# A change to a kernel

A Trainium2 kernel in raw Bass. Each change is traced through the code before it is run; then its result is given, and at the end why.

## The inputs

From the reference program:

~~~python
kernel_name = 'mk_adaln_d1_jaxref_r8_e7a46e'
~~~

The reference program's inputs, by name, type and shape:

~~~text
L0_attn_x: float32 [4, 512, 256]
L0_attn_wq: float32 [2048, 256]
L0_attn_wk: float32 [2048, 256]
L0_attn_wv: float32 [2048, 256]
L0_attn_wo: float32 [256, 2048]
L0_attn_q_norm_w: float32 [128]
L0_attn_k_norm_w: float32 [128]
L0_attn_rope_cos: float32 [256, 64]
L0_attn_rope_sin: float32 [256, 64]
L0_ffn_gate_weight: float32 [64, 256]
L0_ffn_Wg: float32 [64, 176, 256]
L0_ffn_Wu: float32 [64, 176, 256]
L0_ffn_Wd: float32 [64, 256, 176]
L0_ffn_Sg: float32 [352, 256]
L0_ffn_Su: float32 [352, 256]
L0_ffn_Sd: float32 [256, 352]
L0_c: float32 [4, 256]
L0_wmod: float32 [256, 1536]
~~~

## The kernel

This version passes the check below. Parts that the changes do not touch are left out, as marked.

~~~python
from contextlib import ExitStack
import concourse.bass as bass
from concourse import mybir
F32 = mybir.dt.float32
I32 = mybir.dt.int32
U32 = mybir.dt.uint32
F32R = mybir.dt.float32r
ALU = mybir.AluOpType
ACT = mybir.ActivationFunctionType
X = mybir.AxisListType.X
P = 128
B, T, D = 4, 512, 256
TT = T // P
NT = B * TT
NTOK = B * T
KC = D // P
H, DH = 16, 128
CAP = 50.0
E, M = 64, 176
MC = 88
MS = 352
K, NG, GS, TG = 6, 8, 8, 3
# ... lines 23 to 29 left out
SIDE = 12
STEPS = 58
RW = 322
TOK = D + E
NACC = 2
# ... lines 35 to 42 stand in the diff
        def sb(name, shape, dt=F32):
            return ctx.enter_context(nc.sbuf_tensor(name, shape, dt))
        def sem(name):
            return ctx.enter_context(nc.semaphore(name))
        ps = ctx.enter_context(nc.psum_tensor("ps", [P, 8, 512], F32))
        h2_d = nc.dram_tensor("h2_rows", (NTOK, D), F32, kind="Internal").ap()
        buf_d = nc.dram_tensor("slot_rows", (E * C, RW), F32, kind="Internal").ap()
        h2t_d = nc.dram_tensor("h2_transposed", (B, P, KC * T), F32, kind="Internal").ap()
        acc_d = [nc.dram_tensor(f"acc{a}", (NTOK, D), F32, kind="Internal").ap() for a in range(NACC)]
        o95_d = nc.dram_tensor("last_rows", (E, D), F32, kind="Internal").ap()
        xs = sb("xs", [P, NT, D])
        rows = sb("rows", [P, B, 4, D])
        modt = sb("modt", [P, 4, B])
        w95 = sb("w95", [P, NT, E])
# ... lines 57 to 61 left out
        warena = sb("warena", [P, KC * H * 3 * DH])
        wq = warena[:].rearrange("p (k h c) -> p k h c", k=KC, h=H)
# ... lines 64 to 70 left out
        hth = sb("hth", [P, KC, T], F32R)
        htl = sb("htl", [P, KC, T], F32R)
        wh = sb("wh", [P, KC, 3 * DH], F32R)
        wl = sb("wl", [P, KC, 3 * DH], F32R)
        xn = sb("xn", [P, TT, D])
        qt = sb("qt", [P, T])
        kt = sb("kt", [P, T])
        prob = sb("prob", [P, PW])
        vx = sb("vx", [P, 4 * TT * (DH + 1)])
# ... lines 80 to 82 left out
        sq = part(TT * 2 * DH).rearrange("p (i c d) -> p i c d", i=TT, c=2)
        qn = part(TT * DH).rearrange("p (i d) -> p i d", i=TT)
        kr = part(TT * DH).rearrange("p (i d) -> p i d", i=TT)
        on = part(TT * DH).rearrange("p (i d) -> p i d", i=TT)
        ot = part(T)
# ... lines 88 to 91 left out
        def again(shape, dt=F32):
# ... lines 93 to 97 left out
            assert rat[0] <= 8704
# ... lines 99 to 105 left out
        h2s = again([KC, T])
        hit = again([K, E])
        slotm = again([TT, E])
# ... lines 109 to 117 left out
        eif = again([TT * K])
        slotf = again([TT * K])
        sloti = again([TT * K], I32)
# ... lines 121 to 133 left out
        sc = sb("sc", [P, KC, B])
        bst = sb("bst", [P, TT, 6])
        mv = sb("mv", [P, TT, 2])
        rstd = sb("rstd", [P, TT])
# ... lines 138 to 150 stand in the diff
        xgt = qt[:, 0:2 * KC * C].rearrange("p (u k c) -> p u k c", u=2, k=KC)
        gact = kt[0:C, 0:2 * M].rearrange("p (u m) -> p u m", u=2)
        xnf = xn[:].rearrange("p i d -> p (i d)")
# ... lines 154 to 160 stand in the diff
        selr = sb("selr", [P, TT, E], F32R)
        sel = selr[:].bitcast(F32)
        carr = sb("carr", [P, E], F32R)
        iota8 = sb("iota8", [P, NG])
        iotae = sb("iotae", [P, E])
        iota96 = sb("iota96", [P, E])
        iotat = sb("iotat", [P, NT], I32)
        iotat1 = sb("iotat1", [P, NT])
        zrow = sb("zrow", [P, D])
        names = """ld_x0 ld_wq0 ld_x ld_c ld_wmod ld_small ld_wqkv ld_wo ld_gate ld_sh consts fills zeros tables
            silu_c scb_rdy modt_ps rows_ps modt_sb rows_sb clamp cb_rdy g_rdy
            wh_rdy wl_rdy h_full h_high stats aggr var_eps rstd_rdy xn_rdy hmod xt_ps ht_rdy h2t_out h2_out logit_ps
# ... lines 173 to 179 stand in the diff
        xg_in = [sem(f"xg_in{i}") for i in range(XR)]
        w_in = [sem(f"w_in{i}") for i in range(RING)]
        ys = [sem(f"ys{a}") for a in range(NACC)]
        o95s = [sem(f"o95s{i}") for i in range(RING)]
# ... lines 184 to 187 left out
        def cnt(b, n):
            return b * H + (n + 1)
        def head(n):
            return n % H if isinstance(n, int) else n
        def some(count):
            return not (isinstance(count, int) and count <= 0)
        def has_before(b):
            return not (isinstance(b, int) and b == 0)
        def is_last(b):
            return isinstance(b, int) and b == B - 1
        def ln1(b):
            return 0 if isinstance(b, int) and b == 0 else 2 * b - 1
        def ln2(b):
            return 2 * B - 1 if is_last(b) else 2 * b + 2
# ... lines 202 to 204 left out
        def sbank(b):
            return 6 if is_last(b) else SB
        @block.sync
        def _(sp):
# ... lines 209 to 216 left out
            sp.dma_start(xs[:, TT:NT, :], xr[:, TT:NT, :]).then_inc(s["ld_x"], 16)
# ... lines 218 to 225 left out
            sp.wait_ge(s["zeros"], 1)
            for a in range(NACC):
                sp.dma_start(acc_d[a].rearrange("(i p) d -> p i d", p=P),
                             zrow[:].unsqueeze(1).to_broadcast([P, NT, D])).then_inc(s["tables"], 16)
            h2_rows = h2_d.rearrange("(b i p) d -> p b i d", b=B, p=P)
            sp.wait_ge(s["tabw"], 16 * BLANK)
            sp.sem_inc(s["tab_free"], 1)
            with sp.Fori(0, B - 1) as b:
                sp.wait_ge(s["hmod"], 2 * b + 2)
                sp.dma_start(h2_rows[:, bass.ds(b, 1)].squeeze(1), pay[:, :, 0:D]).then_inc(s["h2_out"], 16)
                sp.wait_ge(s["h2s_rdy"], b + 1)
# ... lines 237 to 249 stand in the diff
            sp.dma_start(h2t_d[B - 1], h2s.rearrange("p k t -> p (k t)")).then_inc(s["h2t_out"], 16)
            sp.wait_ge(s["h2t_out"], 16 * B)
            sp.dma_start(h2t[:, B - 1].rearrange("p k t -> p (k t)"), h2t_d[B - 1]).then_inc(s["ld_sh3"], 16)
            sp.wait_ge(s["last_gat"], 16)
            sp.wait_ge(s["tables"], 16 * (1 + NACC))
            sp.wait_ge(s["tabw"], 16 * (NT * K + BLANK))
            sp.dma_start(buf_d.rearrange("(e s) c -> e s c", e=E)[:, C - 1, :], lrow[:]).then_inc(s["last_out"], 16)
            sp.wait_ge(s["last_out"], 16)
# ... lines 258 to 262 left out
            def rows_in(base, u):
                sp.wait_ge(ys[u % NACC], (base + (u - RING + NACC - u % NACC)) * (16 // NACC))
# ... lines 265 to 271 left out
            def sp_period(base, u):
                first = isinstance(base, int) and base == 0
                last = isinstance(base, int) and base == E - XR
                if not (last and u >= XR - RING):
                    gate_up(base, u)
                if not (first and u < 2):
# ... lines 278 to 280 left out
                if not (first and u < RING) and not (last and u >= XR - RING):
# ... lines 282 to 284 left out
            with sp.Fori(1, E // XR - 1) as r:
# ... lines 286 to 294 left out
            for a in range(NACC):
                sp.wait_ge(ys[a], 16 * (E // NACC))
            for b in range(B):
                for a in range(NACC):
                    sp.dma_start(accs[a][:, b * TT:(b + 1) * TT], acc_d[a][b * T:(b + 1) * T].rearrange("(i p) d -> p i d", p=P)).then_inc(acc_in[b], 16)
            for b in range(B):
                sp.wait_ge(s["cmb"], b + 1)
                sp.dma_start(out[b * T:(b + 1) * T].rearrange("(i p) d -> p i d", p=P), xs[:, b * TT:(b + 1) * TT, :]).then_inc(s["outd"], 16)
            sp.wait_ge(s["outd"], 16 * B)
            sp.wait_ge(s["h2_out"], 16 * B)
        @block.gpsimd
        def _(pool):
            def hold(c):
                pool.tensor_tensor(holdp[:, c:c + 1], neghalf[:, 0:1], neghalf[:, 0:1], ALU.mult)
# ... lines 309 to 323 left out
            pool.iota(iotae[:], pattern=[[1, E]], base=0, channel_multiplier=0, allow_small_or_imprecise_dtypes=True).then_inc(s["consts"], 1)
            pool.iota(iota96[:], pattern=[[C, E]], base=0, channel_multiplier=0, allow_small_or_imprecise_dtypes=True).then_inc(s["consts"], 1)
            pool.iota(iotat[:], pattern=[[P, NT]], base=0, channel_multiplier=1, allow_small_or_imprecise_dtypes=True).then_inc(s["consts"], 1)
            pool.iota(iotat1[:], pattern=[[P, NT]], base=1, channel_multiplier=1, allow_small_or_imprecise_dtypes=True).then_inc(s["consts"], 1)
# ... lines 328 to 333 left out
            def norms(b, n):
                pool.wait_ge(s["ss_rdy"], cnt(b, n))
                hold(2)
                pool.tensor_scalar(rtmp[:], ss[:], 1.0 / DH, 1e-6, ALU.mult, ALU.add).then_inc(s["r_tmp"], 1)
                pool.wait_ge(s["r_tmp"], cnt(b, n))
                pool.tensor_tensor(rn[:, bass.ds(head(n), 1), :].squeeze(1), rtmp[:], neghalf[:], ALU.pow).then_inc(s["r_rdy"], 1)
            def mask(b, n):
                pool.wait_ge(s["expd"], cnt(b, n))
                hold(0 if not isinstance(n, int) or n % 2 else 4)
# ... lines 343 to 348 left out
            def table(ks):
                for i, k in ks:
                    pool.indirect_dma_start(buf_d, bass.IndirectOffsetOnAxis(ap=sloti[:, i * K + k:i * K + k + 1], axis=0),
                                            pay[:, i, :], None, bounds_check=E * C - 1, oob_is_err=False).then_inc(s["tabw"], 16)
            ik = [(i, k) for i in range(TT) for k in range(K)]
            def period(b, p):
                static = isinstance(p, int)
                mask(b, p)
                if static and p == 1 and has_before(b):
                    ln_rstd(ln2(b - 1))
# ... lines 359 to 374 stand in the diff
            for p in range(2):
                period(0, p)
            with pool.Fori(2, SIDE) as p:
                period(0, p)
            pool.wait_ge(s["carry"], 3)
            pool.wait_ge(s["tables"], 16 * (1 + NACC))
            with pool.Fori(0, B - 1) as b:
                for p in range(SIDE, H):
                    period(b, p)
                for p in range(SIDE):
                    period(b + 1, p)
            for p in range(SIDE, H):
                period(B - 1, p)
            ln_rstd(ln2(B - 1))
            for i in range(TT // 2):
                pool.wait_ge(s["slot_rdy"], TT * (B - 1) + i + 1)
                table(ik[i * K:(i + 1) * K])
            pool.wait_ge(s["lastp_rdy"], 1)
            pool.wait_ge(s["h2_out"], 16 * B)
            pool.wait_ge(s["lrow_rdy"], 2)
            pool.indirect_dma_start(lrow[:, 0:D], None, h2_d, bass.IndirectOffsetOnAxis(ap=lidx[:, 0:1], axis=0),
                                    bounds_check=NTOK - 1, oob_is_err=False).then_inc(s["last_gat"], 16)
            for i in range(TT // 2, TT):
                pool.wait_ge(s["slot_rdy"], TT * (B - 1) + i + 1)
                table(ik[i * K:(i + 1) * K])
            for e in range(E):
                pool.wait_ge(xg_in[e % XR], 16 * (e // XR + 1))
                pool.wait_ge(s["orow_rdy"], e + 1)
                if e >= NACC:
                    pool.wait_ge(ys[e % NACC], 16 * (e // NACC))
                pool.indirect_dma_start(acc_d[e % NACC], bass.IndirectOffsetOnAxis(ap=xg[0:C, e % XR, TOK:TOK + 1].bitcast(I32), axis=0),
                                        orow[0:C, e % RING, :], None, bounds_check=NTOK - 1, oob_is_err=False,
                                        compute_op=ALU.add).then_inc(ys[e % NACC], 16)
        @block.scalar
        def _(a):
            act_ = nc.scalar.activation
            a.wait_ge(s["ld_c"], 16)
            act_(sc[:], cts[:], ACT.Silu).then_inc(s["silu_c"], 1)
            a.wait_ge(s["silu_c"], 1)
            a.wait_ge(s["modt_ps"], 1)
            act_(modt[:].rearrange("p j b -> p (j b)"), ps[:, 0, 0:4 * B], ACT.Tanh).then_inc(s["modt_sb"], 1)
            a.wait_ge(s["modt_sb"], 1)
            act_(modt[:].rearrange("p j b -> p (j b)"), ps[:, 0, 0:4 * B], ACT.Copy).then_inc(s["modt_sb"], 1)
            def take(b, n):
                a.wait_ge(s["qkv_rdy"], cnt(b, n))
                if some(cnt(b, n - 1)):
                    a.wait_ge(s["ss_rdy"], cnt(b, n - 1))
                act_(sq, ps[:, 0:TT, 0:2 * DH].rearrange("p i (c d) -> p i c d", c=2), ACT.Square).then_inc(s["squared"], 1)
                act_(kr, ps[:, 0:TT, DH:2 * DH], ACT.Copy).then_inc(s["k_copied"], 1)
# ... lines 424 to 429 stand in the diff
                act_(wh[:], wq[:, :, bass.ds(head(n), 1), :].squeeze(2), ACT.Copy).then_inc(s["wh_rdy"], 1)
            def cap(b, n):
                for q, (j, w) in ((1, (0, 512)), (2, (1, 384)), (2, (3, 128)), (3, (2, 256))):
                    a.wait_ge(s["s_rdy"], 3 * cnt(b, n) + (q - 3))
                    act_(prob[:, OFF[j]:OFF[j] + w], sflat[:, OFF[j]:OFF[j] + w], ACT.Tanh,
                         scale=rn[:, bass.ds(head(n), 1), TT + j:TT + j + 1].squeeze(1)).then_inc(s["capped"], 1)
            def exps(b, n):
                a.wait_ge(s["capped"], 4 * cnt(b, n))
                act_(prob[:, 0:1280], prob[:, 0:1280], ACT.Exp, scale=CAP).then_inc(s["expd"], 1)
            def out_t(b, n):
                a.wait_ge(s["ot_ps"], cnt(b, n))
                act_(ot, ps[:, 7, :], ACT.Copy).then_inc(s["ot_rdy"], 1)
            def h2_static(b):
                a.wait_ge(s["xt_ps"], ln2(b) + 1)
                act_(h2s, ps[:, sbank(b):sbank(b) + KC, :], ACT.Copy).then_inc(s["h2s_rdy"], 1)
            def route_exp(b):
                a.wait_ge(s["soft"], b + 1)
                for i in range(TT):
                    ins = act_(lg[:, i, :], ps[:, sbank(b), i * E:(i + 1) * E], ACT.Exp, bias=mx[:, i:i + 1], accum_out=rs[:, i:i + 1])
                ins.then_inc(s["rt_exp"], 1)
            def route_probs(b):
                a.wait_ge(s["sum_inv"], b + 1)
                for i in range(TT):
                    ins = act_(pay[:, i, D:TOK], lg[:, i, :], ACT.Copy, scale=rs[:, i:i + 1])
                ins.then_inc(s["probs"], 1)
            def period(b, p):
                static = isinstance(p, int)
# ... lines 457 to 460 left out
                if isinstance(p, int) and p == 3 and has_before(b):
                    h2_static(b - 1)
                if isinstance(p, int) and p == 4 and has_before(b):
# ... lines 464 to 469 stand in the diff
                    a.wait_ge(s["h2t_out"], 16 * b)
                if static and p == 5 and has_before(b):
# ... lines 472 to 477 stand in the diff
            weights_high(0, 2)
            a.wait_ge(s["ld_wqkv"], 16)
            for p in range(2):
                period(0, p)
            with a.Fori(2, SIDE) as p:
                period(0, p)
            with a.Fori(0, B - 1) as b:
                for p in range(SIDE, H):
                    period(b, p)
                for p in range(SIDE):
                    period(b + 1, p)
            for p in range(SIDE, H):
                period(B - 1, p)
            def shared_silu(j):
                mw = MSC[j % 3][1]
                a.wait_ge(s["sg_ps"], j + 1)
                if j >= 2:
                    a.wait_ge(s["sa_rdy"], j - 1)
                act_(sg[0:mw, j % 2, :], ps[0:mw, 2 * (j % 2), :], ACT.Silu).then_inc(s["sg_act"], 1)
# ... lines 497 to 501 left out
            act_(warm[:], neghalf[:, 0:1], ACT.Exp)
# ... lines 503 to 507 left out
            def e_xgt(e, base):
                a.wait_ge(s["tr1_ps"], base + e + 1)
                act_(xgt[:, e % 2], ps[:, 0, 0:KC * C].rearrange("p (k c) -> p k c", k=KC), ACT.Copy).then_inc(s["xgt_rdy"], 1)
            def e_silu(e, base):
                a.wait_ge(s["gu_ps"], base + e + 1)
                act_(gact[:, e % 2], ps[0:C, 1 + e % 2, 0:M], ACT.Silu).then_inc(s["gact_rdy"], 1)
            def e_orow(e, base):
                a.wait_ge(s["dn_ps"], base + e + 1)
                if isinstance(base, int):
                    if e >= RING:
                        a.wait_ge(ys[e % NACC], 16 * ((e - RING) // NACC + 1))
                        a.wait_ge(o95s[e % RING], 16 * (e // RING))
                else:
                    a.wait_ge(ys[e % NACC], (base + e - RING + NACC - e % NACC) * (16 // NACC))
                    a.wait_ge(o95s[e % RING], (base + e - e % RING) * (16 // RING))
                act_(orow[:, e % RING, :], ps[0:C, 4 + e % 2, 0:D], ACT.Copy,
                     scale=xg[0:C, e % XR, bass.ds(D + (base + e), 1)]).then_inc(s["orow_rdy"], 1)
            def e_period(e, base):
                if e == 0 and isinstance(base, int):
                    e_xgt(0, 0)
                if not (isinstance(base, int) and base + e + 1 >= E):
                    e_xgt(e + 1, base)
                e_silu(e, base)
                if not (isinstance(base, int) and base + e < 2):
                    e_orow(e - 2, base) if e >= 2 or isinstance(base, int) else e_orow(e - 2 + XR, base - XR)
            for e in range(XR):
                e_period(e, 0)
            with a.Fori(1, E // XR - 1) as r:
# ... lines 536 to 542 left out
        def _(v):
            tt, ts, cp = nc.vector.tensor_tensor, nc.vector.tensor_scalar, nc.vector.tensor_copy
# ... lines 545 to 553 left out
            def ln_norm(l, b):
                v.wait_ge(s["aggr"], TT * (l + 1))
                v.wait_ge(s["rstd_rdy"], l + 1)
                for i in range(TT):
                    ts(xn[:, i, :], xs[:, bass.ds(b * TT + i, 1), :].squeeze(1), mv[:, i, 0:1], rstd[:, i:i + 1],
                       ALU.subtract, ALU.mult).then_inc(s["xn_rdy"], 1)
            def h_modulated(b):
                v.wait_ge(s["xt_ps"], ln1(b) + 1)
# ... lines 562 to 570 stand in the diff
                v.wait_ge(s["wh_rdy"], cnt(b, n))
                tt(wl[:], wq[:, :, bass.ds(head(n), 1), :].squeeze(2), wh[:].bitcast(F32), ALU.subtract).then_inc(s["wl_rdy"], 1)
            def x_attended(b):
                v.wait_ge(s["y_added"], cnt(b, H - 1))
                tt(yacc, yacc, rows[:, bass.ds(b, 1), 0:1, :].squeeze(1).to_broadcast([P, TT, D]), ALU.mult).then_inc(s["x2_rdy"], 1)
# ... lines 576 to 580 left out
            def h2_scaled(b):
                v.wait_ge(s["aggr"], TT * (ln2(b) + 1))
                hold(6)
                for i in range(TT):
                    nc.vector.scalar_tensor_tensor(out=xn[:, i, :], in0=xs[:, bass.ds(b * TT + i, 1), :].squeeze(1), scalar=mv[:, i, 0:1],
                                                   in1=rows[:, bass.ds(b, 1), 2:3, :].squeeze(1).squeeze(1), op0=ALU.subtract, op1=ALU.mult).then_inc(s["xn_rdy"], 1)
            def h2_modulated(b):
                v.wait_ge(s["xn_rdy"], TT * (ln2(b) + 1))
                v.wait_ge(s["rstd_rdy"], ln2(b) + 1)
                v.wait_ge(s["tables"], 16 * (1 + NACC))
                v.wait_ge(s["tab_free"], b + 1)
                hold(7)
                for i in range(TT):
                    ins = nc.vector.scalar_tensor_tensor(out=pay[:, i, 0:D], in0=xn[:, i, :], scalar=rstd[:, i:i + 1],
                                                         in1=rows[:, bass.ds(b, 1), 1:2, :].squeeze(1).squeeze(1), op0=ALU.mult, op1=ALU.add)
                ins.then_inc(s["hmod"], 2)
            v.wait_ge(s["silu_c"], 1)
            for k in range(KC):
                cp(scb[:, k], sc[:, k].unsqueeze(2).to_broadcast([P, B, P])).then_inc(s["scb_rdy"], 1)
            def rows_out(b):
                v.wait_ge(s["rows_ps"], b + 1)
                bk = 4 + 2 * (b % 2)
                cp(rows[:, b], ps[:, bk:bk + 2, :].rearrange("p a (u d) -> p (a u) d", d=D)).then_inc(s["rows_sb"], 1)
# ... lines 604 to 608 left out
            def q_scale(b, n):
                v.wait_ge(s["r_rdy"], cnt(b, n))
                v.wait_ge(s["v_copied"], cnt(b, n))
                tt(qn, ps[:, 0:TT, 0:DH], rn[:, bass.ds(head(n), 1), 0:TT].squeeze(1).unsqueeze(2).to_broadcast([P, TT, DH]), ALU.mult).then_inc(s["q_scaled"], 1)
            def qk_t(b, n):
                v.wait_ge(s["qt_ps"], cnt(b, n))
                cp(qt[:], ps[:, 2, :]).then_inc(s["qt_rdy"], 1)
                v.wait_ge(s["kt_ps"], cnt(b, n))
                ts(kt[:], ps[:, 3, :], g[:, bass.ds(head(n), 1)], None, ALU.mult).then_inc(s["kt_rdy"], 1)
            def y_add(b, n):
                v.wait_ge(s["y_rdy"], cnt(b, n))
                if isinstance(n, int) and n == 0:
                    cp(yacc, yps).then_inc(s["y_added"], 1)
# ... lines 622 to 624 left out
            def o_norm(b, n):
                v.wait_ge(s["o_rdy"], cnt(b, n))
                o3 = ps[:, 7, 0:3 * (DH + 1)].rearrange("p (i d) -> p i d", i=3)
                nc.vector.reciprocal(rden[:, 0:3], o3[:, :, DH]).then_inc(s["den_rdy"], 1)
                nc.vector.reciprocal(rden[:, 3:4], ps[:, 6, 256 + DH:257 + DH]).then_inc(s["den_rdy"], 1)
                v.wait_ge(s["den_rdy"], 2 * cnt(b, n))
                tt(on[:, 0:3, :], o3[:, :, 0:DH], rden[:, 0:3].unsqueeze(2).to_broadcast([P, 3, DH]), ALU.mult).then_inc(s["o_normed"], 1)
                ts(on[:, 3, :], ps[:, 6, 256:256 + DH], rden[:, 3:4], None, ALU.mult).then_inc(s["o_normed"], 1)
            def shared_mul(j):
                mw = MSC[j % 3][1]
                v.wait_ge(s["sg_act"], j + 1)
                if j >= NACT:
                    v.wait_ge(s["sdn_ps"], 2 * ((j - NACT) // 3 + 1))
                tt(acts[0:mw, j % NACT, :], ps[0:mw, 2 * (j % 2) + 1, :], sg[0:mw, j % 2, :], ALU.mult).then_inc(s["sa_rdy"], 1)
            rt = [0]
            def step(b, ins, wait=True):
                rt[0] += 1
                ins.then_inc(s["rt"], 1)
                if wait:
                    v.wait_ge(s["rt"], STEPS * b + rt[0])
            def e3(ap, n):
                return ap.unsqueeze(2).to_broadcast([P, TT, n])
            def max8(b, v8, src, keep):
                hold(2)
                for i in range(TT):
                    step(b, nc.vector.max(v8[:, i, :], src[:, i, :]), i == TT - 1)
                step(b, nc.vector.memset(v8[:, :, keep:8], -1.0))
            def taken(b, c, out, v8, src):
                hold(c)
                for i in range(TT):
                    step(b, nc.vector.match_replace(out[:, i, :], v8[:, i, :], src[:, i, :], -1.0), i == TT - 1)
            def route_soft(b):
                rt[0] = 0
                v.wait_ge(s["logit_ps"], b + 1)
                nc.vector.tensor_reduce(mx, ps[:, sbank(b), 0:TT * E].rearrange("p (i e) -> p i e", i=TT), X, ALU.max, negate=True).then_inc(s["soft"], 1)
            def route_groups(b):
                v.wait_ge(s["rt_exp"], b + 1)
                step(b, nc.vector.tensor_reduce(gsc.rearrange("p i n -> p (i n)"), lg.rearrange("p i (n c) -> p (i n) c", n=NG), X, ALU.max))
# ... lines 663 to 665 left out
                step(b, nc.vector.scalar_tensor_tensor(out=tmp.rearrange("p i (n c) -> p (i n) c", n=NG),
                                                       in0=gm.rearrange("p i n -> p (i n)").unsqueeze(2).to_broadcast([P, TT * NG, GS]), scalar=0.0,
                                                       in1=lg.rearrange("p i (n c) -> p (i n) c", n=NG), op0=ALU.is_lt, op1=ALU.mult))
            def route_experts(b):
                max8(b, w8, tmp, K)
                taken(b, 5, left, w8, tmp)
                ts(selr[:], left, 0.0, None, ALU.is_lt).then_inc(s["sel_rdy"], 1)
            def route_counts(b):
                hold(3)
                for i in range(TT):
                    step(b, nc.vector.max_index(ei[:, i, :], w8[:, i, :], tmp[:, i, :]), i == TT - 1)
                step(b, cp(eif.rearrange("p (i k) -> p i k", i=TT), ei[:, :, 0:K]))
                step(b, cp(pay[:, :, TOK].bitcast(I32), iotat[:, bass.ds(b * TT, TT)]), False)
            def route_slots(b):
                v.wait_ge(s["sel_rdy"], b + 1)
                v.wait_ge(s["pos_rdy"], b + 1)
                posv = ps[:, sbank(b), 0:TT * E].rearrange("p (i e) -> p i e", e=E)
                step(b, ts(over, posv, float(C - 1), SKIP, ALU.is_ge, ALU.mult))
                tt(slotm, posv, iota96[:].unsqueeze(1).to_broadcast([P, TT, E]), ALU.add).then_inc(s["pos_used"], 1)
                v.wait_ge(s["pos_used"], b + 1)
# ... lines 686 to 708 stand in the diff
                nc.vector.scalar_tensor_tensor(out=gate_rows, in0=gate_rows, scalar=-1.0, in1=gate_rows, op0=ALU.mult, op1=ALU.max).then_inc(s["clamp"], 1)
                v.wait_ge(s["clamp"], 4 * n + 2)
                ts(gate_rows, gate_rows, 0.25, None, ALU.max).then_inc(s["clamp"], 1)
                v.wait_ge(s["clamp"], 4 * n + 3)
                nc.vector.scalar_tensor_tensor(out=gate_rows, in0=sign, scalar=-1.0, in1=gate_rows, op0=ALU.add, op1=ALU.mult).then_inc(s["clamp"], 1)
                v.wait_ge(s["clamp"], 4 * n + 4)
            sign = w95[:].rearrange("p i e -> p (i e)").rearrange("p (b d) -> p b d", b=B)
            def period(b, p):
                if not (is_last(b) and isinstance(p, int) and p == H - 1):
                    qk_t(b, p + 1)
                if not has_before(b) and isinstance(p, int) and p < 2:
# ... lines 720 to 723 left out
                if isinstance(p, int) and has_before(b):
                    if p == 1:
                        x_attended(b - 1)
                        ln_stats(ln2(b - 1), b - 1)
# ... lines 728 to 738 stand in the diff
                        ln_norm(ln1(b + 1), b + 1)
                    if p == H - 3:
                        h_modulated(b + 1)
                if not (is_last(b) and isinstance(p, int) and p >= H - 2):
# ... lines 743 to 758 stand in the diff
            tt(css[:].rearrange("p a h -> p (a h)"), css[:].rearrange("p a h -> p (a h)"), css[:].rearrange("p a h -> p (a h)"), ALU.mult).then_inc(s["g_rdy"], 1)
            tt(qkws[:, 0:1], qkws[:, 0:1], qkws[:, 1:2], ALU.mult).then_inc(s["g_rdy"], 1)
            v.wait_ge(s["g_rdy"], 2)
            tt(g[:], css[:, 0, :], css[:, 1, :], ALU.add).then_inc(s["g_rdy"], 1)
            v.wait_ge(s["g_rdy"], 3)
            ts(g[:], g[:], qkws[:, 0:1], DH ** -0.5 / CAP, ALU.mult, ALU.mult).then_inc(s["g_rdy"], 1)
            v.wait_ge(s["modt_sb"], 2)
            ts(modt[:, 2:4, :], modt[:, 2:4, :], 1.0, None, ALU.add).then_inc(s["modt_sb"], 1)
            v.wait_ge(s["g_rdy"], 4)
# ... lines 768 to 774 stand in the diff
            weights_low(0, 1)
            rows_out(0)
            rows_out(1)
            qk_t(0, 0)
# ... lines 779 to 784 left out
            cp(trir[:], tri[:]).then_inc(s["pos_w"], 1)
            ts(onesr[:], tri[:], 0.0, 1.0, ALU.mult, ALU.add).then_inc(s["pos_w"], 1)
# ... lines 787 to 789 left out
            with v.Fori(2, SIDE) as p:
                period(0, p)
            ts(carr[:], iotae[:], 0.0, None, ALU.mult).then_inc(s["carry"], 1)
            nc.vector.memset(lastp, 0.0).then_inc(s["carry"], 1)
            nc.vector.memset(sloti, NOSLOT).then_inc(s["carry"], 1)
            v.wait_ge(s["carry"], 3)
            v.wait_ge(s["cb_rdy"], 1)
            with v.Fori(0, B - 1) as b:
                for p in range(SIDE, H):
                    period(b, p)
                for p in range(SIDE):
                    period(b + 1, p)
            for p in range(SIDE, H):
                period(B - 1, p)
            def x_most(b):
                v.wait_ge(s["y_added"], cnt(b, H - 2))
                xb = xs[:, b * TT:(b + 1) * TT, :]
                tt(yacc, yacc, rows[:, b, 0:1, :].to_broadcast([P, TT, D]), ALU.mult).then_inc(s["x2_rdy"], 1)
                v.wait_ge(s["x2_rdy"], 2 * b + 1)
                tt(xb, xb, yacc, ALU.add).then_inc(s["x2_rdy"], 1)
            def x_last(b):
# ... lines 811 to 813 left out
                tt(yacc, yps, rows[:, b, 0:1, :].to_broadcast([P, TT, D]), ALU.mult).then_inc(s["y_added"], 1)
# ... lines 815 to 818 left out
            def shared_half(b, q):
                v.wait_ge(s["sdn_ps"], 2 * b + (q + 1))
                if b > 0:
                    v.wait_ge(s["x_shared"], b)
                tt(shr[:, 2 * q:2 * q + 2, :], ps[:, 4 + q, :].rearrange("p (i d) -> p i d", i=2),
                   rows[:, b, 3:4, :].to_broadcast([P, 2, D]), ALU.mult).then_inc(s["shr_rdy"], 1)
            def shared_res(b):
                v.wait_ge(s["shr_rdy"], 2 * b + 2)
                xb = xs[:, b * TT:(b + 1) * TT, :]
                tt(xb, xb, shr, ALU.add).then_inc(s["x_shared"], 1)
# ... lines 829 to 839 left out
            shared_mul(3)
            shared_half(0, 0)
            route_soft(B - 1)
            route_groups(B - 1)
# ... lines 844 to 854 stand in the diff
            v.wait_ge(s["last_in"], 1)
            ts(lastf, lastf, -1.0, 0.0, ALU.add, ALU.max).then_inc(s["last_in"], 1)
            v.wait_ge(s["last_in"], 2)
            cp(lidx[:], lastf).then_inc(s["lastp_rdy"], 1)
            shared_add(1)
            shared_mul(7)
            for q in range(4):
                v.wait_ge(s["w95_ps"], q + 1)
                cp(w95t[:, q * T:(q + 1) * T], ps[0:E, 6 + q % 2, :]).then_inc(s["w95_sb"], 1)
# ... lines 864 to 869 left out
            def e_mul(e, base):
                v.wait_ge(s["gact_rdy"], base + e + 1)
                v.wait_ge(s["gu_ps"], base + e + 1)
                tt(act[:, e % 2], ps[0:C, 1 + e % 2, M:2 * M], gact[:, e % 2], ALU.mult).then_inc(s["act_rdy"], 1)
            def e_act_t(e, base):
                v.wait_ge(s["tr2_ps"], base + e + 1)
                cp(actt[:, e % 2], ps[0:MC, 3, 0:2 * C].rearrange("p (m c) -> p m c", m=2)).then_inc(s["actt_rdy"], 1)
            def e_period(e, base):
                e_mul(e, base)
                if not (isinstance(base, int) and base + e < 1):
# ... lines 880 to 882 left out
            with v.Fori(0, (E - 2) // 2) as r:
# ... lines 884 to 887 left out
            for b in range(B):
                sl = slice(b * TT, (b + 1) * TT)
                v.wait_ge(acc_in[b], 16 * NACC)
                tt(accs[0][:, sl], accs[0][:, sl], accs[1][:, sl], ALU.add).then_inc(s["cmb2"], 1)
                v.wait_ge(s["cmb2"], 3 * b + 1)
                v.wait_ge(s["cmb_ps"], b + 1)
                tt(accs[0][:, sl], ps[:, 2 * b:2 * b + 2, :].rearrange("p a (u d) -> p (a u) d", d=D), accs[0][:, sl], ALU.add).then_inc(s["cmb2"], 1)
                v.wait_ge(s["cmb2"], 3 * b + 2)
                tt(accs[0][:, sl], accs[0][:, sl], rows[:, b, 3:4, :].to_broadcast([P, TT, D]), ALU.mult).then_inc(s["cmb2"], 1)
                v.wait_ge(s["cmb2"], 3 * b + 3)
                tt(xs[:, sl], xs[:, sl], accs[0][:, sl], ALU.add).then_inc(s["cmb"], 1)
        @block.tensor
        def _(pe):
# ... lines 901 to 907 left out
            def mod_rows(b):
                for h in range(2):
                    for k in range(KC):
                        last = mm(ps[:, 4 + 2 * (b % 2) + h, :], scb[:, k, b, :], wmods[:, k, 2 * D + h * T:2 * D + (h + 1) * T],
# ... lines 912 to 918 left out
            def qkv(b, n):
# ... lines 920 to 923 left out
                if isinstance(n, int) and n % H == 0:
                    pe.wait_ge(s["ht_rdy"], KC * (b + n // H + 1))
                pe.wait_ge(s["wl_rdy"], cnt(b, n))
                for i in range(TT):
# ... lines 928 to 931 left out
                    for k in range(KC):
                        for m, (hp, wp) in enumerate(((hth, wh), (hth, wl), (htl, wh))):
                            last = mm(ps[:, i, 0:3 * DH], hp[:, k, i * P:(i + 1) * P], wp[:, k, :],
                                      start=(k == 0 and m == 0), stop=(k == KC - 1 and m == 2))
                last.then_inc(s["qkv_rdy"], 1)
# ... lines 937 to 945 left out
            def scores(b, n):
# ... lines 947 to 950 left out
                for j, w in ((0, 512), (1, 384), (3, 128), (2, 256)):
                    if j == 2 and some(cnt(b, n - 1)):
                        pe.wait_ge(s["o_normed"], 2 * cnt(b, n - 1))
                    last = mm(sflat[:, OFF[j]:OFF[j] + w], kt[:, j * P:(j + 1) * P], qt[:, T - w:T], start=True, stop=True)
# ... lines 955 to 966 left out
            def pv(b, n):
# ... lines 968 to 970 left out
                for i in range(TT):
                    o = ps[:, 7, i * (DH + 1):(i + 1) * (DH + 1)] if i < 3 else ps[:, 6, 256:257 + DH]
                    for j in range(i + 1):
                        c = OFF[j] + (i - j) * P
                        last = mm(o, prob[:, c:c + P], vx[:, bass.ds((vslot(n) * TT + j) * (DH + 1), DH + 1)],
# ... lines 976 to 978 left out
            def h1_t(b):
                pe.wait_ge(s["xn_rdy"], TT * (ln1(b) + 1))
                xn_t(xn, SB if has_before(b) else 0)
            def h2_t(b):
                pe.wait_ge(s["hmod"], 2 * b + 2)
                xn_t(pay, sbank(b))
            def router(b):
                pe.wait_ge(s["h2s_rdy"], b + 1)
# ... lines 987 to 998 left out
            def shared_up(j):
                b, m = j // 3, j % 3
                m0, mw = MSC[m]
                if j >= 2:
                    pe.wait_ge(s["sa_rdy"], j - 1)
                for u in range(2):
                    for k in range(KC):
                        last = mm(ps[0:mw, 2 * (j % 2) + u, :], sgus[:, k, u, m0:m0 + mw], h2t[:, b, k, :], start=(k == 0), stop=(k == KC - 1))
                last.then_inc(s["sg_ps"], 1)
            def period(b, p):
                static = isinstance(p, int)
# ... lines 1010 to 1012 left out
                if not (is_last(b) and static and p == H - 1):
                    qk_t(b, p + 1)
                if static and p in (3, 4, 8) and has_before(b) or static and p == H - 3 and not is_last(b):
                    pe.wait_ge(s["capped"], 4 * cnt(b, p))
                    if p == 3:
                        h2_t(b - 1)
                    elif p == 4:
                        router(b - 1)
                    elif p == 8:
                        positions(b - 1)
                    else:
# ... lines 1024 to 1030 stand in the diff
                if static and p == 3 and has_before(b):
                    pe.wait_ge(s["h2s_rdy"], b)
                if static and p == 4 and has_before(b):
                    pe.wait_ge(s["rt_exp"], b)
                if static and p == 8 and has_before(b):
                    pe.wait_ge(s["pos_used"], b)
                if static and p == H - 3 and not is_last(b):
                    pe.wait_ge(s["h_full"], KC * (b + 2))
# ... lines 1039 to 1057 left out
            with pe.Fori(2, SIDE) as p:
                period(0, p)
            with pe.Fori(0, B - 1) as b:
                for p in range(SIDE, H):
                    period(b, p)
                for p in range(SIDE):
                    period(b + 1, p)
            for p in range(SIDE, H):
# ... lines 1066 to 1069 left out
            def shared_down(b, qs=(0, 1)):
                pe.wait_ge(s["sa_rdy"], b * 3 + 3)
                if b > 0:
                    pe.wait_ge(s["shr_rdy"], 2 * b)
                for q in qs:
                    for i in range(2 * q, 2 * q + 2):
                        for m, (m0, mw) in enumerate(MSC):
                            last = mm(ps[:, 4 + q, (i % 2) * D:(i % 2 + 1) * D], acts[0:mw, (3 * b + m) % NACT, i * P:(i + 1) * P], sds[0:mw, m, :],
                                      start=(m == 0), stop=(m == 2))
                    last.then_inc(s["sdn_ps"], 1)
# ... lines 1080 to 1087 stand in the diff
            pe.wait_ge(s["rt_exp"], B)
            positions(B - 1)
            shared_up(5)
            shared_up(6)
# ... lines 1092 to 1096 left out
            for q in range(4):
                if q >= 2:
                    pe.wait_ge(s["w95_sb"], q - 1)
                for i in range(TT):
                    last = pe.transpose(ps[0:E, 6 + q % 2, i * P:(i + 1) * P], w95[:, q * TT + i, :], ident[:])
                last.then_inc(s["w95_ps"], 1)
            shared_up(8)
            pe.wait_ge(s["ld_sh3"], 16)
# ... lines 1105 to 1109 left out
            pe.wait_ge(s["w95_sb"], 4)
            pe.wait_ge(s["shr_rdy"], 2 * B)
# ... lines 1112 to 1129 left out
            def down(e, base):
                pe.wait_ge(s["actt_rdy"], base + e + 1)
                if not (isinstance(base, int) and base + e < 2):
# ... lines 1133 to 1136 left out
            def period(e, base, r):
                static = isinstance(base, int)
                if not (static and base + e + 1 >= E):
                    tr1(e + 1, base, r + 1 if e + 1 < XR else r + 2)
                gu(e, base, (XR // RING) * r + (e // RING + 1))
                if not (static and base + e < 1):
                    tr2(e + XR - 1, base - XR) if e < 1 else tr2(e - 1, base)
                if not (static and base + e < 2):
# ... lines 1145 to 1148 left out
            with pe.Fori(1, E // XR - 1) as r:
# ... lines 1150 to 1158 left out
            for b in range(B):
                for i in range(TT):
                    t = b * TT + i
                    last = mm(ps[:, 2 * b + i // 2, (i % 2) * D:(i % 2 + 1) * D], w95t[:, t * P:(t + 1) * P], o95, start=True, stop=True)
                last.then_inc(s["cmb_ps"], 1)
def kernel(**inputs):
# ... lines 1165 to 1169 left out
    def headw(name):
        return a(name).reshape(H, DH, D).transpose(2, 0, 1)
    c = np.ascontiguousarray
    arrays = {
        "x": a("L0_attn_x").reshape(NTOK, D),
        "wqkv": np.concatenate([headw("L0_attn_wq"), headw("L0_attn_wk"), headw("L0_attn_wv")], axis=2)
                .reshape(KC, P, H, 3 * DH).transpose(1, 0, 2, 3),
        "wo": a("L0_attn_wo").reshape(D, H, DH).transpose(2, 1, 0),
        "qkw": np.stack([a("L0_attn_q_norm_w"), a("L0_attn_k_norm_w")], axis=1),
        "cossin": np.stack([np.repeat(a("L0_attn_rope_cos")[:H].T, 2, axis=0),
# ... lines 1180 to 1198 left out
~~~

## The check

Each version is built for the chip and then run in the instruction-level simulator with its race detector on. The run must end, and the outputs must be finite and agree with the reference within bounds. A version can fail by a data race, a semaphore race, a deadlock, NaN or inf, wrong values, a read of memory that it has not written, or a refusal by the build. The simulator fills memory that was never written with NaN and refuses most reads of bytes that still belong to an earlier tile.

## Change 1, to the kernel above

~~~diff
--- before.py
+++ after.py
@@ -35,8 +35,8 @@
 NACT = 5
 SKIP = 8192.0
 NOTOK = 4096
-SPREAD = {9: (0, 3), 10: (3, 6), 11: (9, 6), 12: (15, 6), 13: (21, 3)}
-BLANK = 9
+SPREAD = {9: (0, 3), 10: (3, 4), 11: (7, 4), 12: (11, 1), 13: (12, 4), 14: (16, 4), 15: (20, 4)}
+BLANK = 13
 NOSLOT = 16384
 def build(nc, x, wqkv, wo, qkw, cossin, ct, wmod, gate, sgu, sd, wgu, wd, out):
     with ExitStack() as ctx:
@@ -138,13 +138,14 @@
         holdp = sb("holdp", [P, 5])
         warm = sb("warm", [P, 1])
         holdv = sb("holdv", [P, 8])
-        shr = warena[:, 0:TT * D].rearrange("p (i d) -> p i d", i=TT)
-        acts = warena[:, 3072:3072 + NACT * T].rearrange("p (m t) -> p m t", m=NACT)
-        sg = warena[:, 5632:5632 + 2 * T].rearrange("p (a t) -> p a t", a=2)
-        sgus = warena[:, 6656:6656 + KC * 2 * MS].rearrange("p (k u m) -> p k u m", k=KC, u=2)
-        h2t = warena[:, 8064:8064 + B * KC * T].rearrange("p (b k t) -> p b k t", b=B, k=KC)
+        half = H * 3 * DH
+        sgus = warena[:, 0:KC * 2 * MS].rearrange("p (k u m) -> p k u m", k=KC, u=2)
+        shr = warena[:, 1536:1536 + TT * D].rearrange("p (i d) -> p i d", i=TT)
+        acts = warena[:, 2560:2560 + NACT * T].rearrange("p (m t) -> p m t", m=NACT)
+        sg = warena[:, 5120:5120 + 2 * T].rearrange("p (a t) -> p a t", a=2)
+        h2t = warena[:, half:half + B * KC * T].rearrange("p (b k t) -> p b k t", b=B, k=KC)
         sds = wos[:, 8:11, :]
-        w95t = warena[0:E, 1024:1024 + NTOK]
+        w95t = warena[0:E, half + 4096:half + 4096 + NTOK]
         lastf = vx[0:E, 192:193]
         o95 = vx[0:E, 648:904]
         xg = arena2[:, 0:XR * RW].rearrange("p (u d) -> p u d", u=XR)
@@ -154,7 +155,7 @@
         act = xnf[0:C, 0:2 * M].rearrange("p (u m) -> p u m", u=2)
         actt = xnf[0:MC, 512:512 + 4 * C].rearrange("p (u m c) -> p u m c", u=2, m=2)
         orow = wos[0:C, 0:RING, :]
-        accs = [warena[:, (a + 1) * NT * D:(a + 2) * NT * D].rearrange("p (i d) -> p i d", i=NT) for a in range(NACC)]
+        accs = [warena[:, a * NT * D:(a + 1) * NT * D].rearrange("p (i d) -> p i d", i=NT) for a in range(NACC)]
         tri = sb("tri", [P, P])
         trir = sb("trir", [P, P], F32R)
         onesr = sb("onesr", [P, P], F32R)
@@ -173,7 +174,7 @@
             qkv_rdy squared k_copied v_copied ss_rdy r_tmp r_rdy q_scaled qt_ps kt_ps qt_rdy kt_rdy
             s_rdy sum_inv probs pos_w capped expd p_rdy o_rdy den_rdy o_normed ot_ps ot_rdy y_rdy y_added h2s_rdy x2_rdy
             ones_rdy lrow_rdy rt soft rt_exp sel_rdy pos_rdy lastp_rdy lastt_ps slot_rdy tabw tab_free last_in lastp_upd carry pos_used last_gat
-            last_out w95_ps w95_sb ld_sh3 sg_ps sg_act sa_rdy sdn_ps shr_rdy
+            last_out w95_ps w95_sb ld_sh3 ld_sd sg_ps sg_act sa_rdy sdn_ps shr_rdy
             tr1_ps xgt_rdy gu_ps gact_rdy act_rdy tr2_ps actt_rdy dn_ps orow_rdy
             x_shared o95_ld cmb_ps cmb cmb2 outd""".split()
         s = {n: sem(n) for n in names}
@@ -237,13 +238,13 @@
                 sp.dma_start(h2t_d[bass.ds(b, 1)].squeeze(0), h2s.rearrange("p k t -> p (k t)")).then_inc(s["h2t_out"], 16)
                 sp.wait_ge(s["tabw"], 16 * (TT * K * (b + 1) + BLANK))
                 sp.sem_inc(s["tab_free"], 1)
-            sp.wait_ge(s["wl_rdy"], B * H)
+            sp.wait_ge(s["wl_rdy"], cnt(B - 1, 7))
             sp.wait_ge(s["h2t_out"], 16 * (B - 1))
             sp.dma_start(sgus, sgu).then_inc(s["ld_sh"], 16)
             sp.dma_start(h2t[:, 0:B - 1].rearrange("p b k t -> p b (k t)"), h2t_d[0:B - 1].rearrange("b p n -> p b n")).then_inc(s["ld_sh"], 16)
             sp.wait_ge(s["y_rdy"], cnt(B - 1, 11))
-            sp.dma_start(sds[:, 0:2, :], sd[0:2 * P, :].rearrange("(m p) d -> p m d", p=P)).then_inc(s["ld_sh"], 16)
-            sp.dma_start(sds[0:MS - 2 * P, 2, :], sd[2 * P:MS, :]).then_inc(s["ld_sh"], 16)
+            sp.dma_start(sds[:, 0:2, :], sd[0:2 * P, :].rearrange("(m p) d -> p m d", p=P)).then_inc(s["ld_sd"], 16)
+            sp.dma_start(sds[0:MS - 2 * P, 2, :], sd[2 * P:MS, :]).then_inc(s["ld_sd"], 16)
             sp.wait_ge(s["hmod"], 2 * B)
             sp.dma_start(h2_rows[:, B - 1], pay[:, :, 0:D]).then_inc(s["h2_out"], 16)
             sp.wait_ge(s["h2s_rdy"], B)
@@ -359,16 +360,16 @@
                 if static and p == H - 4 and not is_last(b):
                     ln_rstd(ln1(b + 1))
                 first, many = SPREAD[p] if static and p in SPREAD and has_before(b) else (0, 0)
-                if many == 6:
-                    table(ik[first:first + 3])
-                    first += 3
+                if many == 4:
+                    table(ik[first:first + 1])
+                    first += 1
                 if not (is_last(b) and static and p >= H - 2):
                     norms(b, p + 2)
                 if many:
-                    if p == 9:
-                        pool.wait_ge(s["slot_rdy"], TT * b)
+                    if p < SIDE:
+                        pool.wait_ge(s["slot_rdy"], TT * b if p == SIDE - 1 else TT * (b - 1) + (first + min(many, 3) - 1) // K + 1)
                         hold(1)
-                    table(ik[first:first + 3])
+                    table(ik[first:first + min(many, 3)])
             ln_rstd(0)
             norms(0, 0)
             norms(0, 1)
@@ -424,6 +425,11 @@
                 dst = vx[:, bass.ds(vslot(n) * TT * (DH + 1), TT * (DH + 1))].rearrange("p (i d) -> p i d", i=TT)[:, :, 0:DH]
                 a.wait_ge(s["ones_rdy"], 1)
                 act_(dst, ps[:, 0:TT, 2 * DH:3 * DH], ACT.Copy).then_inc(s["v_copied"], 1)
+            def h_high(b):
+                if has_before(b):
+                    a.wait_ge(s["qkv_rdy"], cnt(b - 1, H - 1))
+                a.wait_ge(s["h_full"], KC * (b + 1))
+                act_(hth[:], xn[:].rearrange("p i d -> p (i d)").rearrange("p (k t) -> p k t", k=KC), ACT.Copy).then_inc(s["h_high"], 1)
             def weights_high(b, n):
                 if some(cnt(b, n - 1)):
                     a.wait_ge(s["qkv_rdy"], cnt(b, n - 1))
@@ -464,6 +470,8 @@
                     route_exp(b - 1)
                 if not (is_last(b) and isinstance(p, int) and p >= H - 2):
                     take(b, p + 2)
+                    if static and p == H - 3 and not is_last(b):
+                        h_high(b + 1)
                     if not (is_last(b) and static and p == H - 3):
                         weights_high(b, p + 3)
                 if static and p == 8 and has_before(b):
@@ -472,6 +480,7 @@
                     route_probs(b - 1)
             a.wait_ge(s["ld_wq0"], 16)
             weights_high(0, 0)
+            h_high(0)
             take(0, 0)
             weights_high(0, 1)
             take(0, 1)
@@ -562,9 +571,8 @@
                 for k in range(KC):
                     ts(full[:, k, :], ps[:, (SB if has_before(b) else 0) + k, :], modt[:, 2 + k, bass.ds(b, 1)], modt[:, k, bass.ds(b, 1)], ALU.mult, ALU.add).then_inc(s["h_full"], 1)
             full = xn[:].rearrange("p i d -> p (i d)").rearrange("p (k t) -> p k t", k=KC)
-            def h_split(b):
+            def h_low(b):
                 v.wait_ge(s["h_full"], KC * (b + 1))
-                cp(hth[:], full).then_inc(s["h_high"], 1)
                 v.wait_ge(s["h_high"], b + 1)
                 tt(htl[:], full, hth[:].bitcast(F32), ALU.subtract).then_inc(s["ht_rdy"], KC)
             def weights_low(b, n):
@@ -686,23 +694,23 @@
                 step(b, tt(slotm, over, slotm, ALU.add))
                 v.wait_ge(s["tab_free"], b + 1)
                 v.wait_ge(s["probs"], b + 1)
-                for i in range(TT):
-                    for k in range(K):
-                        ins = nc.vector.scalar_tensor_tensor(out=hit[:, k, :], in0=iotae[:], scalar=eif[:, i * K + k:i * K + k + 1], in1=slotm[:, i, :],
-                                                             op0=ALU.is_equal, op1=ALU.mult, accum_out=slotf[:, i * K + k:i * K + k + 1])
-                        step(b, ins, k == K - 1)
-                    cp(sloti[:, i * K:(i + 1) * K], slotf[:, i * K:(i + 1) * K]).then_inc(s["slot_rdy"], 1)
-            def route_pairs(b):
+            def route_tile(b, i):
+                for k in range(K):
+                    ins = nc.vector.scalar_tensor_tensor(out=hit[:, k, :], in0=iotae[:], scalar=eif[:, i * K + k:i * K + k + 1], in1=slotm[:, i, :],
+                                                         op0=ALU.is_equal, op1=ALU.mult, accum_out=slotf[:, i * K + k:i * K + k + 1])
+                    step(b, ins, k == K - 1)
+                cp(sloti[:, i * K:(i + 1) * K], slotf[:, i * K:(i + 1) * K]).then_inc(s["slot_rdy"], 1)
+            def route_over(b):
                 step(b, nc.vector.scalar_tensor_tensor(out=over, in0=over, scalar=1.0 / SKIP, in1=sel, op0=ALU.mult, op1=ALU.mult))
                 step(b, tt(w95[:, bass.ds(b * TT, TT), :], over, pay[:, :, D:TOK], ALU.mult))
+            def route_last(b):
                 step(b, tt(tmp, sel, e3(iotat1[:, bass.ds(b * TT, TT)], E), ALU.mult))
                 step(b, nc.vector.tensor_reduce(rmax, tmp.rearrange("p i e -> p e i"), X, ALU.max))
                 tt(lastp, lastp, rmax, ALU.max).then_inc(s["lastp_upd"], 1)
                 step(b, nc.vector.tensor_reduce(count, sel.rearrange("p i e -> p e i"), X, ALU.add))
                 step(b, tt(carr[:], carr[:].bitcast(F32), count, ALU.add))
                 v.wait_ge(s["lastp_upd"], b + 1)
-                assert rt[0] == STEPS, rt[0]
-            route = [route_soft, route_groups, route_experts, route_counts, route_slots, route_pairs]
+            route = {4: route_soft, 5: route_groups, 6: route_experts, 7: route_counts, 8: route_slots}
             def clamp_gate(n, c):
                 gate_rows = rows[:, :, c, :]
                 ts(sign, gate_rows, 0.0, 2.0, ALU.is_ge, ALU.mult).then_inc(s["clamp"], 1)
@@ -728,11 +736,19 @@
                     if p == 2:
                         h2_scaled(b - 1)
                         h2_modulated(b - 1)
-                    if 4 <= p < 4 + len(route):
-                        if p == 4:
-                            v.wait_ge(s["h2_out"], 16 * b)
-                            v.wait_ge(s["h2s_rdy"], b)
-                        route[p - 4](b - 1)
+                    if p == 4:
+                        v.wait_ge(s["h2_out"], 16 * b)
+                        v.wait_ge(s["h2s_rdy"], b)
+                    if p in route:
+                        route[p](b - 1)
+                    if 8 <= p < 8 + TT:
+                        route_tile(b - 1, p - 8)
+                    if p == 9:
+                        route_over(b - 1)
+                    if p == 10:
+                        route_last(b - 1)
+                    if p == 7 + TT:
+                        assert rt[0] == STEPS, rt[0]
                 if isinstance(p, int) and not is_last(b):
                     if p == H - 4:
                         ln_stats(ln1(b + 1), b + 1)
@@ -743,16 +759,15 @@
                     squares_sum(b, p + 2)
                 if some(cnt(b, p - 1)):
                     y_add(b, p - 1)
+                o_norm(b, p)
                 if is_last(b) and isinstance(p, int) and p == H - 1:
                     shared_mul(0)
-                o_norm(b, p)
                 if not (is_last(b) and isinstance(p, int) and p >= H - 2):
                     q_scale(b, p + 2)
+                    if isinstance(p, int) and p == H - 3 and not is_last(b):
+                        h_low(b + 1)
                     if not (is_last(b) and isinstance(p, int) and p == H - 3):
                         weights_low(b, p + 3)
-                if isinstance(p, int) and p == H - 3 and not is_last(b):
-                    v.wait_ge(s["qkv_rdy"], cnt(b, H - 1))
-                    h_split(b + 1)
             v.wait_ge(s["ld_x0"], 16)
             ln_stats(0, 0)
             v.wait_ge(s["ld_small"], 32)
@@ -768,7 +783,7 @@
             v.wait_ge(s["modt_sb"], 3)
             ln_norm(0, 0)
             h_modulated(0)
-            h_split(0)
+            h_low(0)
             weights_low(0, 0)
             squares_sum(0, 0)
             q_scale(0, 0)
@@ -844,11 +859,16 @@
             route_experts(B - 1)
             route_counts(B - 1)
             route_slots(B - 1)
+            route_tile(B - 1, 0)
             shared_mul(4)
+            route_tile(B - 1, 1)
             shared_mul(5)
             shared_half(0, 1)
             shared_res(0)
-            route_pairs(B - 1)
+            route_tile(B - 1, 2)
+            route_tile(B - 1, 3)
+            route_over(B - 1)
+            route_last(B - 1)
             shared_mul(6)
             v.wait_ge(s["lastt_ps"], 1)
             nc.vector.tensor_reduce(lastf, ps[0:E, 7, 0:P], X, ALU.max).then_inc(s["last_in"], 1)
@@ -1024,7 +1044,7 @@
                         h1_t(b + 1)
                 if is_last(b) and static and p >= H - 2:
                     if p == H - 2:
-                        pe.wait_ge(s["ld_sh"], 64)
+                        pe.wait_ge(s["ld_sh"], 32)
                     shared_up(p - (H - 2))
                 if not (is_last(b) and static and p >= H - 2):
                     qkv(b, p + 2)
@@ -1080,8 +1100,9 @@
             shared_up(2)
             shared_up(3)
             pe.wait_ge(s["y_added"], cnt(B - 1, H - 1))
+            h2_t(B - 1)
+            pe.wait_ge(s["ld_sd"], 32)
             shared_down(0, (0,))
-            h2_t(B - 1)
             router(B - 1)
             shared_down(0, (1,))
             shared_up(4)
~~~

### Trace

1. Hunks in diff order.
 - `SPREAD` and `BLANK`: 24 table writes now spread over p = 9..15, 13 blanks; touches `tabw`.
 - `warena` views: `sgus`, `shr`, `acts`, `sg`, `h2t`, `w95t` move.
 - `accs` start at `a * NT * D`.
 - New semaphore `ld_sd`.
 - SP: wait on `wl_rdy` lowered to `cnt(B - 1, 7)`; the `sds` loads increment `ld_sd`.
 - Pool: split 1 + 3, per-tile `slot_rdy` waits for p < 12.
 - Scalar: `h_high` writes `hth`, called at start and at p = 13.
 - Vector: `h_split` becomes `h_low`; `route_slots` gives up `route_tile`; `route_pairs` becomes `route_over` and `route_last`; `o_norm` precedes `shared_mul(0)`; `h_low` moves before `weights_low`; the tail order changes.
 - PE: `ld_sh` wait 64 becomes 32; `h2_t(B - 1)` and an `ld_sd` wait precede `shared_down`.

2. SPREAD totals. Counts 3+4+4+1+4+4+4 = 24, starts 0, 3, 7, 11, 12, 16, 20: every pair once. In Pool's `Fori(0, B - 1)`, b is symbolic, so `has_before(b)` is true on trip 0, and p = 12..15 issue 1+4+4+4 = 13 blanks. This equals `BLANK`. `sloti` then holds 16384, over `E*C-1` by the passing code's intent, so these move nothing. The count agrees.

3. Do the slot waits cover the indices? At p = 9 pairs 0..2 need tile 0; the wait is `TT*(b-1) + (0+3-1)//6 + 1`, one tile. At p = 10 pair 3 is tile 0, already waited; pairs 4..6 wait for (4+2)//6+1 = 2 tiles. At p = 11 pair 7 is tile 1; then `TT * b` waits for all four. Vector makes tiles 0..3 at p = 8..11, before that period's `squares_sum`, and what the tiles need of Pool (`tab_free`, norms and masks among it) is work that Pool issues before the slot waits. Covered, with no cycle there.

4. `rt` counting. `route_soft` zeroes it at p = 4; the steps are only regrouped, so the count is unchanged, and the assert sits at p = 11 after tile 3. `slotf` is read by `cp` after the wait on the step with k == K-1. The DVE order is kept by those waits; the Trainium skill's VectorE page says that the DRAIN after each op does not make a same-engine read-after-write safe.

5. `h_high` and `h_low`. `h_high(b+1)` waits `qkv_rdy` for `cnt(b, H-1)` before overwriting `hth`, and `h_full`. That `qkv` is issued by PE at p = 13, and PE needs only `h_full` and earlier products there. `h_low` waits `h_high`, so `htl` is overwritten after the same matmuls. PE's `qkv(b+1, 0)` waits `ht_rdy`. `weights_high` follows on Scalar, and wants nothing of `h_low`. Both names have writers; this closes.

6. Arena. `sgus` covers 0..1408, the k = 0 weights of heads 0..3 (384 each). `h2t[:, 0:3]` covers 6144..9216, the k = 1 weights of heads 0..7. `wl_rdy >= 56` means heads 0..7 of batch 3 have been read by `wl`, and `wl` waits on `wh`. So the early load is ordered by the line `sp.wait_ge(s["wl_rdy"], cnt(B - 1, 7))`. `shr` (1536..2560), `acts` (2560..5120), `sg` (5120..6144) are disjoint from one another and from `sgus`.

7. When does SP reach those loads? They come after SP's `Fori(0, B - 1)`, trips b = 0, 1, 2, each ending in `sp.wait_ge(s["tabw"], 16 * (TT * K * (b + 1) + BLANK))`. On trip 2 this is 16 * (72 + 13) = 16 * 85. Which Pool instruction supplies the 85th? The `tabw` increments come from `table`. Batch 2's pairs go out at p = 9, 10, 11 of `period(3, p)` inside the loop and at p = 12..15 of `period(B - 1, p)`: pairs 20..23 at p = 15. Before them only 81 have been issued. The earlier SPREAD ended at p = 13.

8. Can Pool issue p = 15 on its own? `period` opens with `mask(b, p)`, whose first line is `pool.wait_ge(s["expd"], cnt(b, n))`, here cnt(3, 15) = 64. Scalar's `exps(3, 15)` waits for `capped` 4 * 64, and `cap` waits for `s_rdy` up to 3 * 64. That takes `scores(3, 15)` on PE.

9. Where is PE? In `period(3, 14)` it runs lines 1010 to 1012 (left out), then `qk_t(b, p + 1)` = `qk_t(3, 15)`, and then, with `is_last(b)` and p == H - 2, `pe.wait_ge(s["ld_sh"], 32)` before `shared_up(0)`. Could `scores(3, 15)` precede this? It reads `kt` and `qt` of head 15. Vector writes these after `qt_ps` and `kt_ps` of head 15, which come from that same `qk_t(3, 15)`. The lines between `qk_t` and the `ld_sh` wait are printed, and hold no `scores`. So `scores(3, 15)` lies behind the wait on PE's stream.

10. Could `ld_sh` reach 32 otherwise? The former wait was 64 for the four loads printed, so these two DMAs, `sgus` and `h2t`, are its remaining sources. Both lie behind SP's `tabw` wait. The cycle: PE at p = 14 waits `ld_sh`; SP waits `tabw` 16 * 85 with 16 * 81 possible; Pool waits `expd` 64; Scalar waits `s_rdy` for head 15; PE must issue it. No member has another exit, on any schedule.

11. Was the cycle absent before? There the 72nd pair went out at p = 13, whose mask and `norms(3, 15)` need PE's stream only up to `qkv(3, 15)`, ahead of PE's p = 14. So the tail at p = 14 and 15 creates it. For trips 0 and 1, `tab_free` is next needed by Vector at p = 2 of the following batch, after Pool's p = 15, so those trips advance.

12. Remaining places. `ld_sd` is waited at 32 by PE before `shared_down` and fed by two DMAs, consistent. `accs` at 0..8192 are filled only after the expert loop's `ys` waits. In the tail `route_tile` calls keep order 0..3, then `route_over` and `route_last`. None of these is reached if step 10 holds.

13. Weighing. No race was found in the regions run before batch 3, p = 14; left-out arena lines hide some overlaps of `slotm`, `eif` and `over`. The circular wait of step 10 is certain on every schedule and comes before the tail. The forecast is a hang: PE, SP, Pool and Scalar stop in the last batch.

Verdict before the run: it deadlocks (chance of passing: 4 in 100).

### Result

The version deadlocked.

~~~text
DeadlockException: Deadlock detected!
simulate(): machine quiescent with 34 timeline(s) still parked — deadlock:
  core 0 I-103: parked on SemWait { wait: SyncWait { sync_type: semaphore, id: 176, ant_name: Some("tabw"), wait_mode: sem_ge_reg, wait_value: None, wait_reg: Some("SP_tmp_100") }, receive_overhead_ns: 0 }
  core 0 I-2153: parked on SemWait { wait: SyncWait { sync_type: semaphore, id: 150, ant_name: Some("s_rdy"), wait_mode: sem_ge_imm, wait_value: Some(190), wait_reg: None }, receive_overhead_ns: 8 }
  core 0 I-3489: parked on SemWait { wait: SyncWait { sync_type: semaphore, id: 162, ant_name: Some("y_rdy"), wait_mode: sem_ge_imm, wait_value: Some(62), wait_reg: None }, receive_overhead_ns: 11 }
[cut]
~~~

## Trying a fix

Step 10 found it. The SP `tabw` park is its link. `s_rdy` 190 is Scalar's first `cap(3, 15)` wait, 3 * 64 - 2; `y_rdy` 62 is Vector's `y_add(3, 13)`. SP must issue both `ld_sh` loads before waiting for 16 * 85, keeping that wait before the last `tab_free`.

~~~diff
--- before.py
+++ after.py
@@ -230,13 +230,11 @@
                              zrow[:].unsqueeze(1).to_broadcast([P, NT, D])).then_inc(s["tables"], 16)
             h2_rows = h2_d.rearrange("(b i p) d -> p b i d", b=B, p=P)
-            sp.wait_ge(s["tabw"], 16 * BLANK)
-            sp.sem_inc(s["tab_free"], 1)
             with sp.Fori(0, B - 1) as b:
+                sp.wait_ge(s["tabw"], 16 * (TT * K * b + BLANK))
+                sp.sem_inc(s["tab_free"], 1)
                 sp.wait_ge(s["hmod"], 2 * b + 2)
                 sp.dma_start(h2_rows[:, bass.ds(b, 1)].squeeze(1), pay[:, :, 0:D]).then_inc(s["h2_out"], 16)
                 sp.wait_ge(s["h2s_rdy"], b + 1)
                 sp.dma_start(h2t_d[bass.ds(b, 1)].squeeze(0), h2s.rearrange("p k t -> p (k t)")).then_inc(s["h2t_out"], 16)
-                sp.wait_ge(s["tabw"], 16 * (TT * K * (b + 1) + BLANK))
-                sp.sem_inc(s["tab_free"], 1)
             sp.wait_ge(s["wl_rdy"], cnt(B - 1, 7))
             sp.wait_ge(s["h2t_out"], 16 * (B - 1))
@@ -246,4 +244,6 @@
             sp.dma_start(sds[:, 0:2, :], sd[0:2 * P, :].rearrange("(m p) d -> p m d", p=P)).then_inc(s["ld_sd"], 16)
             sp.dma_start(sds[0:MS - 2 * P, 2, :], sd[2 * P:MS, :]).then_inc(s["ld_sd"], 16)
+            sp.wait_ge(s["tabw"], 16 * (TT * K * (B - 1) + BLANK))
+            sp.sem_inc(s["tab_free"], 1)
             sp.wait_ge(s["hmod"], 2 * B)
             sp.dma_start(h2_rows[:, B - 1], pay[:, :, 0:D]).then_inc(s["h2_out"], 16)
~~~

The loads now need only `wl_rdy` 56 and finished `h2t_out`, so PE passes p = 14, head 15 proceeds and Pool reaches 85 writes. `tab_free` still rises four times behind the same counts, and its last rise precedes the `hmod` wait that needs it. The loads run earlier, but `wl_rdy` covers their weight ranges. The main risk is the tail, not yet run, and hidden arena overlaps with the delayed route tiles. Chance of passing: 80 in 100.

The patched version passed the check.

The pass confirms that the ring is cut and that the tail runs; the patched version was not run on a chip. It cures the fault and gives up none of the change. Two wordings need correcting. "SP must issue both" loads first: delaying PE's `ld_sh` wait and `shared_up` could also open the ring. "The loads now need only": they also stay behind trip 2's `tabw` 16 * 61, `hmod` and `h2s_rdy` waits.

## Why change 1 failed

The rule comes from the code: an engine issues its stream in order, so a ring of waits, each with its only supply behind another, never opens. The earlier kernel was safe because its pairs ended at p = 13, before PE's `ld_sh` wait.

A chip would hang too: the Trainium skill's page on debugging hangs names unsatisfiable semaphore waits as a cause.

The trace in hindsight. The forecast of a hang was right. Steps 7 to 10 decided it, and they hold.

Recounted: blanks 1 + 4 + 4 + 4 = 13; before p = 15, 13 + 68 = 81 writes; the target is 85.

Step 2 leaned on a left-out value, C, for the blanks being out of bounds. Step 10 took the two loads as the only remaining `ld_sh` sources by inference; the patched version, which issues them before the last `tabw` wait, passed. Step 11's "the tail at p = 14 and 15" blames too much: the park at `s_rdy` 190 shows Scalar in `cap(3, 15)`, which overwrites `prob`, so `exps(3, 14)` must stand before it in Scalar's stream, though Scalar's period order is left out. `mask(3, 14)` therefore does not need the `ld_sh` loads; pairs 20..23 at p = 15 close the ring.

Step 12 judged the tail from reading alone, and the failing version reached none of it, since PE and Vector both stopped in p = 14; the patched version ran it through.

To carry over. When work that feeds a semaphore is spread into later periods, find every in-order queue that waits for an increment that now comes later, and check that nothing whose only supply lies behind that wait is needed by the work, directly or through other engines.
